# A change to a kernel

A Trainium2 kernel in raw Bass. Each change is traced through the code before it is run; then its result is given, and at the end why.

## The inputs

The reference program's inputs, by name, type and shape:

~~~text
x: float32 [6250, 256]
src: int32 [200000]
dst: int32 [200000]
edge_weight: float32 [200000]
node_vec: float32 [6250]
L0_gnn_gat_w: float32 [256, 256]
L0_gnn_gat_a_src: float32 [4, 64]
L0_gnn_gat_a_tgt: float32 [4, 64]
L0_gnn_gat_b: float32 [256]
L0_gnn_ln_local_g: float32 [256]
L0_gnn_ln_local_b: float32 [256]
L0_gnn_ln_global_g: float32 [256]
L0_gnn_ln_global_b: float32 [256]
L0_gnn_ln2_g: float32 [256]
L0_gnn_ln2_b: float32 [256]
L0_gnn_in_proj_w: float32 [512, 256]
L0_gnn_conv_w: float32 [256, 4]
L0_gnn_conv_b: float32 [256]
L0_gnn_x_proj_w: float32 [48, 256]
L0_gnn_dt_proj_w: float32 [256, 16]
L0_gnn_dt_proj_b: float32 [256]
L0_gnn_A_log: float32 [256, 16]
L0_gnn_D_param: float32 [256]
L0_gnn_out_proj_w: float32 [256, 256]
L0_gnn_wl: float32 [256, 256]
L0_gnn_wg: float32 [256, 256]
L0_gnn_ff1_w: float32 [512, 256]
L0_gnn_ff1_b: float32 [512]
L0_gnn_ff2_w: float32 [256, 512]
L0_gnn_ff2_b: float32 [256]
L0_ffn_Wg: float32 [256, 8]
L0_ffn_bg: float32 [8]
L0_ffn_W1: float32 [8, 256, 512]
L0_ffn_b1: float32 [8, 512]
L0_ffn_W2: float32 [8, 512, 256]
L0_ffn_b2: float32 [8, 256]
~~~

## The kernel

This version passes the check below. Parts that the changes do not touch are left out, as marked.

~~~python
from contextlib import ExitStack
import numpy as np
import concourse.bass as bass
from concourse import mybir
ALU = mybir.AluOpType
ACT = mybir.ActivationFunctionType
F32 = mybir.dt.float32
BF16 = mybir.dt.bfloat16
I32 = mybir.dt.int32
AX_X = mybir.AxisListType.X
RMAX = bass.bass_isa.ReduceOp.max
P = 128
N, D, E = 6250, 256, 200000
NT = -(-N // P)
NP = NT * P
LAST = N - (NT - 1) * P
TG = 7
KD = D // P
NH, FO = 4, 64
ROW = D + NH
SC = 512
NJ = SC // P
ES = -(-E // SC)
NQ = ES + NT - 1
QT = 4
EC = QT * P - (NT - 1)
GU = 4
SRC_HI, SRC_LO = NP // FO, FO
DC = 1564
DB = 34
NS, DR, CONV = 16, 16, 4
TC, RB = 224, 112
TS = TC // RB
# ... lines 34 to 37 left out
NE, HID = 8, 512
HT = HID // P
TOP = 2
RX = D + 1
PR = 2 * P
# ... lines 43 to 50 stand in the diff
def apart(eng, passed):
    eng.sem_inc(passed, 1)
def from_one(nc, *sems):
    for x in sems:
        nc.gpsimd.sem_inc(x, 1)
    nc.all_engine_barrier()
def from_sixteen(sp, w, dram, *sems):
    for n, x in enumerate(sems):
        sp.dma_start(dram["spare"][n], w["iota"][0:16, 0:16]).then_inc(x, 16)
    for x in sems:
        sp.wait_ge(x, 16)
class Slot:
    def __init__(self, i, n):
        self.i, self.n, self.number = i, n, i * BODY + n
    def __add__(self, slots):
        return Slot(self.i, self.n + slots)
    def __sub__(self, slots):
        return Slot(self.i, self.n - slots)
    def of(self, length):
        return self.i * (BODY // length) + self.n // length
class Steps:
    def __init__(self, eng, sem, i=0, per=0, first=1):
        self.eng, self.sem, self.i, self.per, self.n, self.first = eng, sem, i, per, 0, first
    def __call__(self, ins, wait=True):
        self.n += 1
        ins.then_inc(self.sem, 1)
# ... lines 77 to 79 left out
    def wait(self):
        self.eng.wait_ge(self.sem, self.first + self.i * self.per + self.n)
    def end(self):
        assert self.n == self.per, (self.sem, self.n, self.per)
def build(nc, a, out):
    ctx = ExitStack()
    with ctx:
        def keep(name, shape, dt=F32):
            return ctx.enter_context(nc.sbuf_tensor(name, shape, dt))
        held = []
        def sem(name):
            held.append(nc.alloc_semaphore(name=name))
            return held[-1]
        def stage(run, *more):
            run(nc, sem, w, *more)
# ... lines 95 to 98 left out
        w = {
            "iota": keep("iota", [P, 512]), "part": keep("part", [P, 1]), "ident": keep("ident", [P, P]),
            "before": keep("before", [P, P]), "ones": keep("ones", [P, P]),
            "score": keep("score", [P, NT, 2 * NH]),
            "rank": keep("rank", [P, NT], I32), "eps": keep("eps", [P, 1]),
        }
# ... lines 105 to 110 stand in the diff
            "routed_x": nc.dram_tensor("routed_x", [(NE * CAP + 1) * PR, RX], F32).ap(),
            "spare": nc.dram_tensor("spare", [TG, 16, 16], F32).ap(),
            "out": out,
        }
        stage(constants)
        with nc.sbuf_tensor("XN", [P, NT, D], F32) as XN:
            w.update(XN=XN)
            stage(project, a, dram)
# ... lines 119 to 125 stand in the diff
                    nc.sbuf_tensor("taken", [P, NE], F32) as taken, nc.sbuf_tensor("plan", [1, 2, EP], I32) as plan_of:
                w.update(W2=W2, taken=taken, plan=plan_of)
                stage(nodes, a, dram)
                stage(plan, dram)
                stage(experts, a, dram)
def constants(nc, sem, w):
    drawn, step = sem("iota_drawn"), sem("const_step")
    from_one(nc, drawn, step)
    with nc.sbuf_tensor("iota_i", [P, 512], I32) as iota_i, nc.sbuf_tensor("part_i", [P, 1], I32) as part_i, \
            nc.Block() as block:
        @block.gpsimd
        def _(pool):
            nc.gpsimd.iota(iota_i[:], pattern=[[1, 512]], base=0, channel_multiplier=0).then_inc(drawn, 1)
            nc.gpsimd.iota(part_i[:], pattern=[[1, 1]], base=0, channel_multiplier=1).then_inc(drawn, 1)
# ... lines 140 to 143 left out
            done(nc.vector.tensor_copy(w["iota"][:], iota_i[:]))
            done(nc.vector.tensor_copy(w["part"][:], part_i[:]))
            done(nc.vector.memset(w["ones"][:], 1.0))
            done(nc.vector.memset(w["eps"][:], EPS))
            done(nc.vector.tensor_scalar(w["ident"][:], w["iota"][:, 0:P], w["part"][:, 0:1], None, ALU.is_equal))
            done(nc.vector.tensor_scalar(w["before"][:], w["iota"][:, 0:P], w["part"][:, 0:1], None, ALU.is_lt))
def project(nc, sem, w, a, dram):
    loaded = [sem(f"x_loaded{j}") for j in range(TG)]
    w_loaded, scaled, stats, root = sem("gat_w_loaded"), sem("x_scaled"), sem("x_stats"), sem("x_root")
    turned, turned_sb, rows, rows_sb = sem("xn_turned"), sem("xn_turned_sb"), sem("proj_rows"), sem("proj_rows_sb")
    stored = [sem(f"table_stored{j}") for j in range(TG)]
    passed = sem("passed")
    wv, wv_sb, eps_set, kept = sem("score_weights"), sem("score_weights_sb"), sem("eps_set1"), sem("score_kept")
    with ExitStack() as ctx:
        sb = lambda n, s, t=F32: ctx.enter_context(nc.sbuf_tensor(n, s, t))
        ps = lambda n, s: ctx.enter_context(nc.psum_tensor(n, s, F32))
# ... lines 160 to 164 left out
        pT = [ps(f"px_pt{b}", [P, KD, P]) for b in range(2)]
# ... lines 166 to 172 left out
        def _(sp):
# ... lines 174 to 176 left out
            with sp.Fori(0, NT // TG) as i:
                for j in range(TG):
                    sp.wait_ge(scaled, 1 + i * TG)
# ... lines 180 to 211 left out
                nc.vector.tensor_copy(w["score"][:, bass.ds(i * TG, TG), :], TR[:, :, D:]).then_inc(kept, 1)
# ... lines 213 to 224 left out
        def _(pe):
# ... lines 226 to 232 left out
            with pe.Fori(0, NT // TG) as i:
                def turn(j):
                    pe.wait_ge(scaled, 1 + i * TG + j + 1)
                    pe.wait_ge(turned_sb, 1 + i * TG + max(j - 1, 0))
                    for k in range(KD):
                        mm = nc.tensor.transpose(pT[j % 2][:, k, :], XS[:, j, k * P:(k + 1) * P], w["ident"][:])
                    mm.then_inc(turned, 1)
# ... lines 240 to 261 left out
def degrees(nc, sem, w, a, dram):
    loaded, split, hot, hot_used, keyed, stored = (sem(f"deg_{n}") for n in (
        "loaded", "split", "hot", "hot_used", "keyed", "stored"))
    with ExitStack() as ctx:
        sb = lambda n, s, t=F32: ctx.enter_context(nc.sbuf_tensor(n, s, t))
        src, hi_i, lo_i = sb("dg_src", [P, DC], I32), sb("dg_hi", [P, DC], I32), sb("dg_lo", [P, DC], I32)
        hi, lo, iota = sb("dg_hif", [P, DC], BF16), sb("dg_lof", [P, DC], BF16), sb("dg_iota", [P, P], BF16)
# ... lines 269 to 288 left out
            done(nc.vector.tensor_copy(iota[:], w["iota"][:, 0:P]))
# ... lines 290 to 314 left out
def ranks(nc, sem, w, a, dram):
    loaded, turned, part, placed, stored, kept, blank, below, summed, one = (sem(f"rank_{n}") for n in (
        "loaded", "turned", "part", "placed", "stored", "kept", "blank", "below", "summed", "one"))
    with ExitStack() as ctx:
        sb = lambda n, s, t=F32: ctx.enter_context(nc.sbuf_tensor(n, s, t))
        KB, KC, less = sb("rk_kb", [P, NP]), sb("rk_kc", [P, NT]), sb("rk_less", [P, 2, NP], BF16)
        KR, pK = sb("rk_kr", [NT, P]), ctx.enter_context(nc.psum_tensor("rk_pk", [P, NT], F32))
        same, R, RF = sb("rk_same", [P, 2, P]), sb("rk_r", [P, NT, 3]), sb("rk_rf", [P, NT])
        ONE, after, ALL = sb("rk_one", [P, 1], BF16), sb("rk_after", [P, P]), sb("rk_all", [P, NT])
        pC = ctx.enter_context(nc.psum_tensor("rk_pc", [P, NT], F32))
        Z, ZR = sb("rk_blank", [RB, 2 * TS, D]), sb("rk_blank_row", [P, 2, RX])
# ... lines 326 to 338 left out
        def _(pe):
            pe.wait_ge(loaded, 32)
            nc.tensor.transpose(pK[:], KR[:], w["ident"][0:NT, 0:NT]).then_inc(turned, 1)
            pe.wait_ge(one, 2)
            nc.tensor.matmul(pC[:], less[:, 0, 0:P], less[:, 0, 0:NT], start=True, stop=False, skip_group_check=True)
            for t in range(1, NT):
# ... lines 345 to 348 left out
                mm.then_inc(summed, 1)
        @block.vector
        def _(dve):
            done = Steps(dve, part)
            nc.vector.memset(Z[:], 0.0).then_inc(blank, 1)
            nc.vector.memset(ZR[:, :, 0:D], 0.0).then_inc(blank, 1)
            for r in range(2):
                nc.vector.tensor_scalar(ZR[:, r, D:], w["part"][:], float(NP + r * P), None, ALU.add).then_inc(blank, 1)
            nc.vector.memset(R[:, 0, 0:1], 0.0)
            dve.wait_ge(loaded, 32)
            dve.wait_ge(turned, 1 + 1)
# ... lines 360 to 362 left out
            done(nc.vector.tensor_scalar(after[:], w["before"][:], -1.0, 1.0, ALU.mult, ALU.add))
            for t in range(NT):
                k = KC[:, t:t + 1]
                if t:
                    if t >= 2:
                        dve.wait_ge(summed, max(t - 2, 1))
# ... lines 369 to 372 left out
                done(nc.vector.scalar_tensor_tensor(same[:, 0], KB[:, t * P:(t + 1) * P], k, w["before"][:], ALU.is_le,
                                                    ALU.mult, accum_out=R[:, t, 1:2]), wait=False)
# ... lines 375 to 377 left out
            dve.wait_ge(below, NT - 1)
            done(nc.vector.tensor_reduce(RF[:], R[:], AX_X, ALU.add))
            done(nc.vector.tensor_scalar(ALL[:], w["iota"][:, 0:NT], -float(P), float(P * (NT - 1)), ALU.mult, ALU.add))
            done(nc.vector.tensor_tensor(RF[:], RF[:], ALL[:], ALU.add))
            dve.wait_ge(summed, NT - 1)
# ... lines 383 to 385 left out
        def _(pool):
            pool.wait_ge(placed, 1 + 1)
            for t in range(NT):
                pool.indirect_dma_start(
                    out=dram["sorted_x"], in_=w["XN"][:, t, :], in_offset=None,
                    out_offset=bass.IndirectOffsetOnAxis(ap=w["rank"][:, t:t + 1], axis=0)).then_inc(stored, 16)
            pool.wait_ge(stored, 16 * NT)
# ... lines 393 to 406 stand in the diff
        B = NT - 1
        VI, VF, TH = sb("pt_vi", [B, ES], I32), sb("pt_vf", [B, ES]), sb("pt_th", [B, 2])
        LE, BK, AT = sb("pt_le", [B, ES]), sb("pt_bk", [B, 1]), sb("pt_at", [B, 1])
        GE = sb("pt_ge", [B, QT * P])
# ... lines 411 to 416 stand in the diff
        from_one(nc, step, below, turned, picked, most, copied)
        block = ctx.enter_context(nc.Block())
        score, TSC = w["score"], w["tile_score"]
# ... lines 420 to 425 stand in the diff
            done(nc.vector.tensor_reduce(top[:], score[:, :, 0:NH].rearrange("p t h -> p h t"), AX_X, ALU.max))
            dve.wait_ge(loaded, 16)
            done(nc.vector.tensor_copy(VF[:], VI[:]))
            done(nc.vector.tensor_scalar(TH[:, 0:1], w["part"][0:B, 0:1], float(P), float(P), ALU.mult, ALU.add))
            done(nc.vector.tensor_scalar(LE[:], VF[:], TH[:, 0:1], 0.0, ALU.is_lt, ALU.add, accum_out=BK[:]))
            done(nc.vector.tensor_tensor(AT[:], BK[:], w["part"][0:B, 0:1], ALU.add))
            nc.vector.tensor_scalar(GE[:], w["iota"][0:B, :], AT[:, 0:1], None, ALU.is_gt).then_inc(below, 1)
            dve.wait_ge(turned, 1 + 1)
            done(nc.vector.tensor_copy(tile_of[:], pRow[:]))
            done(nc.vector.tensor_scalar(KC[:], pCol[:], -float(P), None, ALU.mult), wait=False)
            for t in range(QT):
                done(nc.vector.tensor_scalar(QC[:, t:t + 1], w["part"][:], float(t * P), None, ALU.add), wait=False)
            done.wait()
            done(nc.vector.tensor_tensor(CC[:], QC[:], pCol[:], ALU.subtract))
# ... lines 440 to 464 stand in the diff
            nc.tensor.matmul(pRow[:], w["ones"][0:B, 0:1], GE[:], start=True, stop=True)
            for t in range(QT):
                mm = nc.tensor.matmul(pCol[:, t:t + 1], GE[:, t * P:(t + 1) * P], w["ones"][0:B, 0:1], start=True,
# ... lines 468 to 478 stand in the diff
            pool.wait_ge(step, 1 + 1)
            nc.gpsimd.partition_all_reduce(top_all[:], top[:], P, RMAX).then_inc(most, 1)
            pool.wait_ge(picked, 1 + 1)
            for t in range(QT):
                for s_, name in ((0, "src"), (1, "dst")):
# ... lines 484 to 503 stand in the diff
        WO, CW, CB = sb("mb_wo", [P, KD, D]), sb("mb_cw", [P, KD, CONV]), sb("mb_cb", [P, KD])
        DTB, DP, A = sb("mb_dtb", [P, KD]), sb("mb_dp", [P, KD]), sb("mb_a", [P, KD, NS])
        AE, SEL = sb("mb_ae", [P, KD, NS]), sb("mb_sel", [3 * 2 * NS, 2 * NS, P], BF16)
        X, XT, XR = sb("mb_x", [RB, TS, D]), sb("mb_xt", [P, KD, TC]), sb("mb_xr", [P, KD, CONV - 1 + TC])
        XC, SZ, DT, U = (sb(f"mb_{n}", [P, 2, KD, TC]) for n in ("xc", "sz", "dt", "u"))
        CV, V, EX, LN, T1 = (sb(f"mb_{n}", [P, KD, TC]) for n in ("cv", "v", "ex", "ln", "t1"))
        MASK = sb("mb_mask", [P, KD, TC], I32)
        PARTS, MID = sb("mb_parts", [3 * 2 * NS, 2, TC], BF16), sb("mb_mid", [2 * NS, TC], BF16)
        REST = sb("mb_rest", [2 * NS, TC])
        DTR = sb("mb_dtr", [BX, TC])
# ... lines 514 to 520 stand in the diff
        ACC = w["ACC"]
        xs = dram["sorted_x"].rearrange("(c r p) d -> c p r d", p=RB, r=TS)
        ys = dram["sorted_y"].rearrange("(c r p) d -> c p r d", p=RB, r=TS)
        block = ctx.enter_context(nc.Block())
        early = lambda v, least: isinstance(v, int) and v < least
# ... lines 526 to 532 left out
        def _(pool):
            half = BODY // 2
            def fill(i, h):
                nc.gpsimd.tensor_copy(IX[:, h], srcT[:, bass.ds(i * BODY + h * half, half), :]).then_inc(s["index"], 1)
            def slot(S):
                b, q, h = S.n % (2 * GU), S.number, S.n // half
                if not early(q, 2 * GU):
                    pool.wait_ge(s["summed"], q - 2 * GU + 1)
# ... lines 541 to 545 left out
                if S.n % half == 0:
                    pool.wait_ge(s["index"], S.i * 2 + h + 1)
# ... lines 548 to 559 left out
        def _(sp):
            fold = lambda n: a[n].rearrange("(k p) n -> p k n", p=P)
            for dst, name in ((WI, "in_proj_wT"), (WP, "x_proj_wT"), (WO, "out_proj_wT"), (CW, "conv_w"), (A, "A_log")):
                sp.dma_start(dst[:], fold(name)).then_inc(s["weights"], 16)
            sp.dma_start(WD[2 * NS:, :], a["dt_proj_wT"]).then_inc(s["weights"], 16)
            for dst, name in ((CB, "conv_b"), (DTB, "dt_proj_b"), (DP, "D_param")):
                sp.dma_start(dst[:], a[name]).then_inc(s["weights"], 16)
            def load(c):
                if not early(c, 1):
                    sp.wait_ge(s["xT"], c)
                at = xs[bass.ds(c, 1)].rearrange("o p r d -> p (o r) d")
                sp.dma_start(X[:], at).then_inc(s["x"], 16)
# ... lines 572 to 583 stand in the diff
            store(NC - 1)
            sp.wait_ge(s["stored"], 16 * NC)
        @block.vector
        def _(dve):
            nc.vector.memset(ACC[:], 0.0).then_inc(s["cleared"], 1)
            nc.vector.memset(EM[:], -3e38).then_inc(s["cleared"], 1)
            for b in range(3):
                q = slice(b * 2 * NS, (b + 1) * 2 * NS)
                nc.vector.tensor_tensor(
# ... lines 593 to 628 stand in the diff
            def scale(p):
                q, n = p.number, p.n
                g, at = n // GU % 2, slice(n % GU * NJ, (n % GU + 1) * NJ)
                dve.wait_ge(s["weight"], p.of(GU) + 1)
                rows = G[g][:, at, 0:D].rearrange("p j (h f) -> p j h f", h=NH)
                nc.vector.tensor_tensor(rows, rows, G[g][:, at, D:].unsqueeze(3).to_broadcast([P, NJ, NH, FO]),
                                        ALU.mult).then_inc(s["scaled"], 1)
            def add(p):
                q = p.number
                k = dve.value_load(tile_of[0:1, bass.ds(q, 1)], min_val=0, max_val=NT - 1)
                at = ACC[:, bass.ds(k, 1), :].rearrange("p o d -> p (o d)")
# ... lines 640 to 646 stand in the diff
                if not early(m, 2):
                    dve.wait_ge(s["h"], (m - 1) * KD)
                nc.vector.tensor_tensor(dB[:, n % 2], U[:, n // NS % 2], pBC[n % 2][:, 0, :].unsqueeze(1).to_broadcast([P, KD, TC]),
                                        ALU.mult).then_inc(s["dB"], 1)
            def scan(p, k):
                m, n = p.number, p.n
                if k == 0:
                    dve.wait_ge(s["dB"], m + 1)
                    dve.wait_ge(s["dA"], m + 1)
                    if not early(m, 2):
                        dve.wait_ge(s["h0"], m - 1)
                nc.vector.tensor_tensor_scan(H[:, n % 2, k, :], dA[:, n % 2, k, :], dB[:, n % 2, k, :],
                                             H0[:, k, n % NS:n % NS + 1], ALU.mult, ALU.add).then_inc(s["h"], 1)
            def read_out(p):
                m, n = p.number, p.n
                dve.wait_ge(s["h"], (m + 1) * KD)
                if not early(m, 2):
# ... lines 664 to 670 stand in the diff
                elif at in (6, 7):
                    dve.wait_ge(s["in_sb"], c + 1)
                    for t in ((0, 1) if at == 6 else (2, 3)):
                        for k in range(KD):
# ... lines 675 to 682 left out
                elif at == 10:
# ... lines 684 to 687 left out
                    nc.vector.tensor_copy(MID[:], REST[:]).then_inc(s["bx_mid"], 1)
                elif at == 11:
                    dve.wait_ge(s["bx_mid"], c + 1)
                    nc.vector.tensor_tensor(PARTS[4 * NS:, b, :], REST[:], MID[:], ALU.subtract).then_inc(s["bx_lo"], 1)
# ... lines 692 to 725 left out
                nc.vector.tensor_tensor(Y[:], Y[:], SZ[:, b], ALU.mult).then_inc(s["gated"], 1)
            def slot(S, last=False):
                n, c = S.n, S.of(NS)
# ... lines 729 to 760 stand in the diff
            run(dve, slot)
            slot(Slot(0, SLOTS), last=True)
            add(Slot(0, SLOTS - 2))
            add(Slot(0, SLOTS - 1))
            give_out(NC - 1, (NC - 1) % 2)
            dve.wait_ge(s["added"], SLOTS)
            nc.vector.tensor_reduce(top[:], EM[:].rearrange("p c h -> p h c"), AX_X, ALU.max).then_inc(s["top"], 1)
            dve.wait_ge(s["all"], 1)
        @block.scalar
# ... lines 770 to 781 stand in the diff
                    act.wait_ge(s["h"], (m - 1) * KD)
                for k in range(KD):
                    ins = nc.scalar.activation(dA[:, n % 2, k, :], DT[:, n // NS % 2, k, :], ACT.Exp,
                                               scale=A[:, k, n % NS:n % NS + 1])
                ins.then_inc(s["dA"], 1)
            def prepare(c, b, at):
                if at == 3:
                    act.wait_ge(s["xT"], c + 1)
                    nc.scalar.copy(XT[:], wide(pM[0])).then_inc(s["xT_sb"], 1)
                elif at == 5:
                    act.wait_ge(s["history"], c + 1)
                    act.wait_ge(s["in"], c + 1)
                    nc.scalar.copy(XR[:, :, CONV - 1:], wide(pM[1])).then_inc(s["in_sb"], 1)
# ... lines 795 to 802 left out
                elif at == 10:
                    act.wait_ge(s["bx"], c + 1)
                    nc.scalar.copy(PARTS[0:2 * NS, b, :], pM[1][0:2 * NS, 0:TC]).then_inc(s["bx_hi"], 1)
                    act.wait_ge(s["bx_rest"], c + 1)
                    nc.scalar.copy(DTR[2 * NS:, :], pM[1][2 * NS:BX, 0:TC]).then_inc(s["dt_row"], 1)
                    act.wait_ge(s["bx_mid"], c + 1)
                    nc.scalar.copy(PARTS[2 * NS:4 * NS, b, :], MID[:]).then_inc(s["bx_mid_sb"], 1)
                elif at == 11:
# ... lines 811 to 815 left out
                    nc.scalar.activation(LN[:], V[:], ACT.Abs).then_inc(s["abs"], 1)
                    act.wait_ge(s["abs"], c + 1)
                    nc.scalar.activation(EX[:], LN[:], ACT.Exp, scale=-1.0).then_inc(s["e"], 1)
                elif at == 12:
                    act.wait_ge(s["e"], c + 1)
                    nc.scalar.activation(LN[:], EX[:], ACT.Ln, bias=1.0).then_inc(s["ln"], 1)
                elif at == 14:
                    act.wait_ge(s["dt"], c + 1)
            def give_out(c, at):
                if at == 3:
                    act.wait_ge(s["o"], c + 1)
                    nc.scalar.copy(O[:], wide(pM[1])).then_inc(s["o_sb"], 1)
                elif at == 5:
                    act.wait_ge(s["oT"], c + 1)
                    if not early(c, 1):
                        act.wait_ge(s["stored"], c * 16)
                    nc.scalar.copy(OR[:], pM[0][0:RB, :].rearrange("p (r d) -> p r d", r=TS)).then_inc(s["oT_sb"], 1)
# ... lines 833 to 839 stand in the diff
                if not early(c, 1):
# ... lines 841 to 848 stand in the diff
            run(act, slot)
            give_out(NC - 1, 3)
            give_out(NC - 1, 5)
# ... lines 852 to 884 stand in the diff
                m, n = p.number, p.n
                if n % NS == 0:
                    pe.wait_ge(s["bx_mid_sb"], p.of(NS) + 1)
                    pe.wait_ge(s["bx_lo"], p.of(NS) + 1)
# ... lines 889 to 894 left out
            def sum_up(p):
                m, n = p.number, p.n
                pe.wait_ge(s["hc"], m + 1)
                if n % NS == 0 and not early(m, NS):
                    pe.wait_ge(s["skip"], p.of(NS) * KD)
                nc.tensor.matmul(pY[:], w["ident"][:], HC[:, n % 2], start=n % NS == 0,
                                 stop=n % NS == NS - 1).then_inc(s["y"], 1)
# ... lines 902 to 940 left out
            def give_out(c, at):
# ... lines 942 to 946 left out
                elif at == 4:
                    pe.wait_ge(s["o_sb"], c + 1)
                    pe.wait_ge(s["xT_sb"], c + 3)
                    for r in range(TS):
                        for k in range(KD):
                            mm = nc.tensor.transpose(pM[0][0:RB, r * D + k * P:r * D + (k + 1) * P],
                                                     O[:, k, r * RB:(r + 1) * RB], w["ident"][:])
                    mm.then_inc(s["oT"], 1)
# ... lines 955 to 962 stand in the diff
                if not early(S.number, 2):
                    gather_sums(S - 2)
# ... lines 965 to 974 stand in the diff
            run(pe, slot)
            sum_up(Slot(0, SLOTS - 1))
            gather_sums(Slot(0, SLOTS - 2))
            gather_sums(Slot(0, SLOTS - 1))
# ... lines 979 to 986 left out
def nodes(nc, sem, w, a, dram):
    s = {n: sem(f"nd_{n}") for n in (
# ... lines 989 to 993 left out
    with ExitStack() as ctx:
        sb = lambda n, s_, t=F32: ctx.enter_context(nc.sbuf_tensor(n, s_, t))
        ps = lambda n, s_: ctx.enter_context(nc.psum_tensor(n, s_, F32))
# ... lines 997 to 1004 left out
        Y = [sb(f"nd_y{b}", [P, TG, D]) for b in range(2)]
# ... lines 1006 to 1008 left out
        X = sb("nd_x", [P, TG, D])
# ... lines 1010 to 1014 left out
        RS, NB = [sb(f"nd_rs{n}", [P, TG]) for n in range(4)], [sb(f"nd_nb{n}", [P, TG]) for n in range(4)]
# ... lines 1016 to 1020 left out
        pT = [ps(f"nd_pt{b}", [P, 4 * P]) for b in range(2)]
        pG = [ps(f"nd_pg{b}", [P, 512]) for b in range(3)]
        pB = [ps(f"nd_pb{b}", [P, 2, D]) for b in range(2)]
        pS = ps("nd_ps", [P, 512])
# ... lines 1025 to 1027 left out
        rows = lambda t, i: t.rearrange("(g j p) d -> g p j d", p=P, j=TG)[i]
# ... lines 1029 to 1128 left out
                nc.vector.tensor_tensor(U[:], U[:], E[:], ALU.add).then_inc(s["added"], 1)
# ... lines 1130 to 1198 left out
                nc.vector.tensor_scalar(U2[i % 2][:, :, D], IDS[:], float(i * GW), None, ALU.add).then_inc(s["id"], 1)
# ... lines 1200 to 1229 left out
            did(nc.vector.tensor_scalar(PRI[:], w["iota"][:, 0:NE], -1.0, float(NE), ALU.mult, ALU.add), wait=False)
            did(nc.vector.tensor_scalar(IDS[:], w["iota"][:, 0:TG], float(P), w["part"][:, 0:1], ALU.mult, ALU.add), wait=False)
# ... lines 1232 to 1234 left out
            did(nc.vector.tensor_scalar(BM[:], w["before"][:], -1.0, None, ALU.add), wait=False)
# ... lines 1236 to 1275 left out
        def _(act):
            def turn_in(i, part):
                for c, (k, src, t) in enumerate(chunks):
# ... lines 1279 to 1286 left out
                    nc.scalar.activation((HLT, HAT)[src][:, k, t * 512:t * 512 + n], pT[u % 2][:, 0:n], ACT.Identity,
                                         bias=b[:, k:k + 1], scale=g[:, k:k + 1]).then_inc(s["turned_sb"], 1)
# ... lines 1289 to 1303 left out
            def second_norm(i, u):
# ... lines 1305 to 1307 left out
                for j in pairs[u]:
                    ins = nc.scalar.activation(U2[i % 2][:, j, 0:D], X[:, j, :], ACT.Identity, bias=NB[3][:, j:j + 1],
                                               scale=RS[3][:, j:j + 1])
# ... lines 1311 to 1320 left out
            def global_norm(i):
                wait(act, "global_stats", i + 1)
                for j in range(TG):
                    ins = nc.scalar.activation(Y[i % 2][:, j, :], Y[i % 2][:, j, :], ACT.Identity, bias=NB[1][:, j:j + 1],
                                               scale=RS[1][:, j:j + 1])
# ... lines 1326 to 1330 left out
            def out_norm(i):
                root(2, slice(0, TG), "out_var", i + 1, "out_root")
                wait(act, "out_stats", i + 1)
                for j in range(TG):
                    ins = nc.scalar.activation(V[:, j, :], V[:, j, :], ACT.Identity, bias=NB[2][:, j:j + 1],
                                               scale=RS[2][:, j:j + 1])
# ... lines 1337 to 1341 left out
            nc.scalar.activation(SL[:], w["tile_score"][:, :, NH:2 * NH], ACT.Exp, bias=M1[:, 0:1], scale=-1.0
                                 ).then_inc(s["slack"], 1)
# ... lines 1344 to 1379 left out
        def _(pe):
# ... lines 1381 to 1444 left out
                        mm = nc.tensor.transpose(pT[n % 2][:, at:at + P], U2[i % 2][:, j, k * P:(k + 1) * P], w["ident"][:])
                mm.then_inc(s["turned"], 1)
            def score(i, u):
# ... lines 1448 to 1487 left out
def plan(nc, sem, w, dram):
    step, blank, ends, stored = sem("pl_step"), sem("pl_blank"), sem("pl_ends"), sem("pl_stored")
    with ExitStack() as ctx:
        sb = lambda n, s, t=F32: ctx.enter_context(nc.sbuf_tensor(n, s, t))
        Z = sb("pl_blank_row", [P, 2, RX])
# ... lines 1493 to 1504 left out
                nc.vector.tensor_scalar(Z[:, r, D:], w["part"][:], float(NP + r * P), None, ALU.add).then_inc(blank, 1)
            done(nc.vector.tensor_scalar(J[:], w["iota"][0:1, 0:CAP], float(PR), None, ALU.mult), wait=False)
            done(nc.vector.scalar_tensor_tensor(CNT[:], w["iota"][0:1, 0:NE], -float(CAP * PR), taken, ALU.mult, ALU.add))
# ... lines 1508 to 1515 left out
            done(nc.vector.scalar_tensor_tensor(BK[:], EO[:], float(CAP), w["iota"][0:1, 0:EP], ALU.mult, ALU.add))
# ... lines 1517 to 1529 left out
def experts(nc, sem, w, a, dram):
    s = {n: sem(f"ex_{n}") for n in ("xT", "xT_sb", "h", "gelu", "y", "y_sb", "noted", "node", "passed", "b2", "asked")}
    loaded, weights = [sem(f"ex_loaded{b}") for b in range(2)], [sem(f"ex_weights{b}") for b in range(2)]
    stored = [sem(f"ex_stored{b}") for b in range(2)]
    with ExitStack() as ctx:
        sb = lambda n, s_, t=F32: ctx.enter_context(nc.sbuf_tensor(n, s_, t))
        ps = lambda n, s_: [ctx.enter_context(nc.psum_tensor(f"{n}{b}", s_, F32)) for b in range(2)]
        X, XT = sb("ex_x", [P, 2, 2, RX]), sb("ex_xt", [P, 2, KD, PR])
        B2 = sb("ex_b2", [P, NE, D])
        W1, B1 = sb("ex_w1", [P, 2, KD, HID]), sb("ex_b1", [P, 2, HT])
        G, Y = sb("ex_g", [P, 2, HT, PR]), sb("ex_y", [P, 2, 2, D])
        NODE, TO = sb("ex_node", [P, 2, 2]), sb("ex_to", [P, 2, 2], I32)
        pX, pH, pY = ps("ex_px", [P, KD, PR]), ps("ex_ph", [P, HT, PR]), ps("ex_py", [P, 2, D])
# ... lines 1543 to 1589 left out
                        mm = nc.tensor.transpose(pX[b][:, k, r * P:(r + 1) * P], X[:, b, r, k * P:(k + 1) * P], w["ident"][:])
# ... lines 1591 to 1687 left out
def layout(i):
# ... lines 1689 to 1691 left out
    dst = np.concatenate([f(i["dst"]), np.full(pad_e, NP - 1, np.int32)])
# ... lines 1693 to 1730 left out
~~~

## The check

Each version is built for the chip and then run in the instruction-level simulator with its race detector on. The run must end, and the outputs must be finite and agree with the reference within bounds. A version can fail by a data race, a semaphore race, a deadlock, NaN or inf, wrong values, a read of memory that it has not written, or a refusal by the build. The simulator fills memory that was never written with NaN and refuses most reads of bytes that still belong to an earlier tile.

## Change 1, to the kernel above

~~~diff
--- before.py
+++ after.py
@@ -43,8 +43,9 @@
 EP = TOP * NT // 2 + NE - 1
 EP += EP % 2
 CAP = -(-(NP + PR) // PR)
-BIG = 1e30
+BIG = 2.0 ** 100
 EPS = 1e-5
+SPREAD = 3 * 2 * NH + 1
 NG = NT // TG
 GW = TG * P
 HW = GW // 2
@@ -105,6 +106,7 @@
         dram = {
             "table": nc.dram_tensor("table", [NP, ROW], F32).ap(),
             "degree": nc.dram_tensor("degree_keys", [NP], F32).ap(),
+            "dst_rows": nc.dram_tensor("dst_rows", [QT * P, SC], BF16).ap(),
             "xn": nc.dram_tensor("xn", [NP, D], F32).ap(),
             "sorted_x": nc.dram_tensor("sorted_x", [NP + 2 * TC, D], F32).ap(),
             "sorted_y": nc.dram_tensor("sorted_y", [NP, D], F32).ap(),
@@ -119,7 +121,7 @@
             stage(degrees, a, dram)
             stage(ranks, a, dram)
         with nc.sbuf_tensor("ACC", [P, NT, ROW], F32) as ACC, nc.sbuf_tensor("emax", [P, NH], F32) as emax, \
-                nc.sbuf_tensor("tile_score", [P, NT, 3 * NH], F32) as tile_score:
+                nc.sbuf_tensor("tile_score", [P, NT, 2 * NH], F32) as tile_score:
             w.update(ACC=ACC, emax=emax, tile_score=tile_score)
             stage(layers, a, dram)
             with nc.sbuf_tensor("W2", [P, NE, HT, D], F32) as W2, \
@@ -393,14 +395,14 @@
 def layers(nc, sem, w, a, dram):
     with ExitStack() as ctx:
         sb = lambda n, s, t=F32: ctx.enter_context(nc.sbuf_tensor(n, s, t))
-        srcT, dstT = sb("eg_src", [P, QT * P, NJ], I32), sb("eg_dst", [P, QT * P, NJ])
+        srcT, parts = sb("eg_src", [P, QT * P, NJ], I32), sb("eg_parts", [P, NT, SPREAD], BF16)
         tile_of = sb("eg_tile", [1, QT * P], I32)
-        pair_tables(nc, sem, w, a, srcT, dstT, tile_of)
-        both_loops(nc, sem, w, a, dram, srcT, dstT, tile_of)
-def pair_tables(nc, sem, w, a, srcT, dstT, tile_of):
+        pair_tables(nc, sem, w, a, dram, srcT, parts, tile_of)
+        both_loops(nc, sem, w, a, dram, srcT, parts, tile_of)
+def pair_tables(nc, sem, w, a, dram, srcT, parts, tile_of):
     loaded, step, below, turned, gathered, picked, most = (sem(f"pt_{n}") for n in (
         "loaded", "step", "below", "turned", "gathered", "picked", "most"))
-    copied = sem("pt_copied")
+    copied, rowed, stored = sem("pt_copied"), sem("pt_rowed"), sem("pt_stored")
     with ExitStack() as ctx:
         sb = lambda n, s, t=F32: ctx.enter_context(nc.sbuf_tensor(n, s, t))
         ps = lambda n, s: ctx.enter_context(nc.psum_tensor(n, s, F32))
@@ -411,6 +413,7 @@
         KC, CC, CI = sb("pt_kc", [P, QT]), sb("pt_cc", [P, QT]), sb("pt_ci", [P, QT], I32)
         QC = sb("pt_qc", [P, QT])
         GI, GF = sb("pt_gi", [P, 2, QT, SC], I32), sb("pt_gf", [P, 2, QT, SC])
+        DR_, REST = sb("pt_rows", [P, QT, SC], BF16), sb("pt_rest", [P, NT, 2 * NH])
         top, top_all = sb("pt_top", [P, NH]), sb("pt_topa", [P, NH])
         pRow, pCol = ps("pt_prow", [1, QT * P]), ps("pt_pcol", [P, QT])
         pT = [ps(f"pt_pt{b}", [P, NJ, P]) for b in range(4)]
@@ -420,6 +423,9 @@
         @block.sync
         def _(sp):
             sp.dma_start(VI[:], a["last_dst"].partition_broadcast(B)).then_inc(loaded, 16)
+            sp.wait_ge(rowed, QT)
+            sp.dma_start(dram["dst_rows"].rearrange("(t p) e -> p t e", p=P), DR_[:]).then_inc(stored, 16)
+            sp.wait_ge(stored, 16)
         @block.vector
         def _(dve):
             done = Steps(dve, step)
@@ -440,25 +446,27 @@
             nc.vector.tensor_copy(CI[:], CC[:]).then_inc(picked, 1)
             dve.wait_ge(most, 1 + 1)
             done(nc.vector.tensor_copy(TSC[:, :, 0:NH], score[:, :, NH:]), wait=False)
-            done(nc.vector.tensor_tensor(TSC[:, :, 2 * NH:], score[:, :, NH:],
+            done(nc.vector.tensor_tensor(REST[:, :, 0:NH], score[:, :, NH:],
                                          top_all[:].unsqueeze(1).to_broadcast([P, NT, NH]), ALU.add))
-            done(nc.vector.scalar_tensor_tensor(TSC[:, :, NH:2 * NH], TSC[:, :, 2 * NH:], 0.2, TSC[:, :, 2 * NH:],
+            done(nc.vector.scalar_tensor_tensor(TSC[:, :, NH:], REST[:, :, 0:NH], 0.2, REST[:, :, 0:NH],
                                                 ALU.mult, ALU.max))
-            done(nc.vector.memset(TSC[:, :, 2 * NH:], BIG))
-            done(nc.vector.tensor_scalar(TSC[:, NT - 1, 2 * NH:], w["part"][:].to_broadcast([P, NH]), float(LAST), BIG,
-                                         ALU.is_lt, ALU.mult))
+            done(nc.vector.tensor_copy(parts[:, :, 0:2 * NH], TSC[:]))
+            done(nc.vector.tensor_tensor(REST[:], TSC[:], parts[:, :, 0:2 * NH], ALU.subtract))
+            done(nc.vector.tensor_copy(parts[:, :, 2 * NH:4 * NH], REST[:]))
+            done(nc.vector.tensor_tensor(REST[:], REST[:], parts[:, :, 2 * NH:4 * NH], ALU.subtract))
+            done(nc.vector.tensor_copy(parts[:, :, 4 * NH:6 * NH], REST[:]))
+            done(nc.vector.memset(parts[:, :, 6 * NH:], BIG))
+            done(nc.vector.tensor_scalar(parts[:, NT - 1, 6 * NH:], w["part"][:], float(LAST), BIG, ALU.is_lt, ALU.mult))
             for t in range(QT):
                 dve.wait_ge(gathered, 2 * 16 * (QT))
                 done(nc.vector.tensor_copy(GF[:, 0, t, :], GI[:, 0, t, :]), wait=False)
                 done(nc.vector.tensor_copy(GF[:, 1, t, :], GI[:, 1, t, :]))
-                done(nc.vector.tensor_scalar(GF[:, 1, t, :], GF[:, 1, t, :], KC[:, t:t + 1], None, ALU.add))
+                nc.vector.tensor_scalar(DR_[:, t, :], GF[:, 1, t, :], KC[:, t:t + 1], None, ALU.add).then_inc(rowed, 1)
             nc.vector.tensor_copy(TH[:, 1:2], TH[:, 0:1]).then_inc(copied, 1)
             for t in range(QT):
-                for s_, dst in ((0, srcT), (1, dstT)):
-                    m = 2 * t + s_
-                    dve.wait_ge(turned, 1 + 2 + m)
-                    nc.vector.tensor_copy(dst[:, t * P:(t + 1) * P, :].rearrange("p q j -> p j q"),
-                                          pT[m % 4][:]).then_inc(copied, 1)
+                dve.wait_ge(turned, 1 + 2 + t)
+                nc.vector.tensor_copy(srcT[:, t * P:(t + 1) * P, :].rearrange("p q j -> p j q"), pT[t % 4][:]
+                                      ).then_inc(copied, 1)
         @block.tensor
         def _(pe):
             pe.wait_ge(below, 1 + 1)
@@ -468,11 +476,9 @@
                                       stop=True, skip_group_check=True)
             mm.then_inc(turned, 1)
             pe.wait_ge(copied, 1 + 1)
-            for m in range(2 * QT):
-                if m >= 4:
-                    pe.wait_ge(copied, 1 + m - 2)
+            for t in range(QT):
                 for j in range(NJ):
-                    mm = nc.tensor.transpose(pT[m % 4][:, j, :], GF[:, m % 2, m // 2, j * P:(j + 1) * P], w["ident"][:])
+                    mm = nc.tensor.transpose(pT[t % 4][:, j, :], GF[:, 0, t, j * P:(j + 1) * P], w["ident"][:])
                 mm.then_inc(turned, 1)
         @block.gpsimd
         def _(pool):
@@ -484,20 +490,23 @@
                     pool.indirect_dma_start(
                         out=GI[:, s_, t, :], out_offset=None, in_=a[name].rearrange("(c e) -> c e", e=SC),
                         in_offset=bass.IndirectOffsetOnAxis(ap=CI[:, t:t + 1], axis=0)).then_inc(gathered, 16)
-def both_loops(nc, sem, w, a, dram, srcT, dstT, tile_of):
+def both_loops(nc, sem, w, a, dram, srcT, parts, tile_of):
     s = {n: sem(f"fl_{n}") for n in (
-        "cleared", "index", "hot", "turned", "turned_sb", "spread", "logit", "shifted", "weight", "scaled", "summed",
+        "cleared", "index", "dst", "away", "hot", "turned", "turned_sb", "spread", "logit", "shifted", "weight", "scaled", "summed",
         "added", "top", "all", "passed",
         "weights", "set", "rate", "x", "xT", "xT_sb", "in", "in_sb", "z_in", "z_sb", "history", "tap", "conv", "xc",
         "bx", "bx_hi", "bx_rest", "bx_mid", "bx_mid_sb", "bx_lo", "dt_row", "dt_in", "v", "abs", "e", "ln", "series",
         "dt", "u", "BC", "dA", "dB", "h", "h0", "hc", "y", "skip", "gated", "o", "o_sb", "oT", "oT_sb", "stored")}
     gathered = [sem(f"fl_gathered{g}") for g in range(2 * GU)]
+    brought = [sem(f"fl_dst{g}") for g in range(4)]
     with ExitStack() as ctx:
         sb = lambda n, s_, t=F32: ctx.enter_context(nc.sbuf_tensor(n, s_, t))
         ps = lambda n, s_: ctx.enter_context(nc.psum_tensor(n, s_, F32))
         IX = sb("el_ix", [P, 2, BODY // 2, NJ], I32)
         G = [sb(f"el_g{g}", [P, GU * NJ, ROW]) for g in range(2)]
-        OH, OHT = sb("el_oh", [P, 2 * GU, NJ, P]), sb("el_oht", [P, 2, NJ, P])
+        OH, OHT = sb("el_oh", [P, 2 * GU, NJ, P]), sb("el_oht", [P, 2, SC], BF16)
+        DST, AWAY = sb("el_dst", [P, 4, SC], BF16), sb("el_away", [P, SC], BF16)
+        LESS, I16, S8 = sb("el_less", [P, 1]), sb("el_ident", [P, P], BF16), sb("el_s8", [P, GU * NJ, 2 * NH])
         Z, L, DM, Q, EM = (sb(f"el_{n}", [P, GU * NJ, NH]) for n in ("z", "l", "dm", "q", "em"))
         top = sb("el_top", [P, NH])
         WI, WP, WD = sb("mb_wi", [P, KD, 2 * D]), sb("mb_wp", [P, KD, BX]), sb("mb_wd", [BX, D])
@@ -514,7 +523,9 @@
         dA, dB, H, HC = (sb(f"mb_{n}", [P, 2, KD, TC]) for n in ("dA", "dB", "h", "hc"))
         H0 = sb("mb_h0", [P, KD, NS])
         Y, O, OR = sb("mb_y", [P, KD, TC]), sb("mb_o", [P, KD, TC]), sb("mb_or", [RB, TS, D])
-        pT, pX, pS = ps("fl_pt", [P, NJ, P]), ps("fl_px", [P, GU * NJ, 3 * NH]), ps("fl_ps", [P, ROW])
+        pT = ctx.enter_context(nc.psum_tensor("fl_pt", [P, 2 * NJ, P], BF16))[:, 0:NJ, :]
+        pX, pS = ps("fl_px", [P, 512]), ps("fl_ps", [P, 512])[:, 0:ROW]
+        pX = pX[:, 0:GU * NJ * SPREAD].rearrange("p (c s) -> p c s", s=SPREAD)
         pBC = [ps(f"fl_pbc{b}", [P, 2, TC]) for b in range(2)]
         pY, pM = ps("fl_py", [P, KD, TC]), [ps(f"fl_pm{b}", [P, 512]) for b in range(2)]
         wide = lambda t: t[:, 0:KD * TC].rearrange("p (k t) -> p k t", k=KD)
@@ -572,12 +583,20 @@
             def store(c):
                 sp.wait_ge(s["oT_sb"], c + 1)
                 sp.dma_start(ys[bass.ds(c, 1)].rearrange("o p r d -> p (o r) d"), OR[:]).then_inc(s["stored"], 16)
+            def rows(p):
+                if not early(p.number, 4):
+                    sp.wait_ge(s["away"], p.number - 3)
+                sp.dma_start(DST[:, p.n % 4, :], dram["dst_rows"][bass.ds(p.number, 1), :].rearrange("o e -> (o e)"
+                             ).partition_broadcast(P)).then_inc(brought[p.n % 4], 16)
             def slot(S):
                 c, at = S.of(NS), S.n % NS
+                rows(S + 4)
                 if at == 2:
                     load(c + 2)
                 if at == 6 and not early(c, 1):
                     store(c - 1)
+            for u in range(4):
+                rows(Slot(0, u))
             load(0)
             load(1)
             run(sp, slot)
@@ -593,36 +612,34 @@
                     SEL[q], w["part"][q, 0:1].unsqueeze(2).to_broadcast([2 * NS, 2 * NS, P]),
                     w["iota"][q, q].unsqueeze(2).to_broadcast([2 * NS, 2 * NS, P]), ALU.is_equal).then_inc(s["set"], 1)
             nc.vector.memset(H0[:], 0.0).then_inc(s["set"], 1)
+            nc.vector.tensor_scalar(LESS[:], w["part"][:], -1.0, None, ALU.mult).then_inc(s["set"], 1)
+            nc.vector.tensor_copy(I16[:], w["ident"][:]).then_inc(s["set"], 1)
             nc.vector.memset(XR[:], 0.0).then_inc(s["set"], 1)
             dve.wait_ge(s["rate"], 1)
             nc.vector.tensor_scalar(A[:], AE[:], -1.0, None, ALU.mult).then_inc(s["set"], 1)
             dve.wait_ge(s["cleared"], 2)
-            dve.wait_ge(s["set"], 6)
-            def hot(p):
-                q, n = p.number, p.n
-                if not early(q, 2 * GU):
-                    dve.wait_ge(s["summed"], q - 2 * GU + 1)
-                nc.vector.tensor_tensor(
-                    OH[:, n % (2 * GU)], w["iota"][:, 0:P].unsqueeze(1).to_broadcast([P, NJ, P]),
-                    dstT[:, bass.ds(q, 1), :].rearrange("p o j -> p (o j)").unsqueeze(2).to_broadcast([P, NJ, P]),
-                    ALU.is_equal).then_inc(s["hot"], 1)
+            dve.wait_ge(s["set"], 8)
             def logits(p):
                 q, n = p.number, p.n
                 g, grp = n // GU % 2, p.of(GU)
                 dve.wait_ge(s["spread"], q + GU)
                 for u in range(GU):
                     dve.wait_ge(gathered[g * GU + u], p.of(2 * GU) * 16 * NJ + 16 * NJ)
-                nc.vector.tensor_tensor(Z[:], G[g][:, :, D:], pX[:, :, 0:NH], ALU.add).then_inc(s["logit"], 1)
+                nc.vector.tensor_reduce(S8[:], pX[:, :, 0:6 * NH].rearrange("p c (s v) -> p c v s", v=2 * NH), AX_X, ALU.add
+                                        ).then_inc(s["logit"], 1)
                 yield
-                dve.wait_ge(s["logit"], grp * 4 + 1)
+                dve.wait_ge(s["logit"], grp * 5 + 1)
+                nc.vector.tensor_tensor(Z[:], G[g][:, :, D:], S8[:, :, 0:NH], ALU.add).then_inc(s["logit"], 1)
+                yield
+                dve.wait_ge(s["logit"], grp * 5 + 2)
                 nc.vector.scalar_tensor_tensor(L[:], Z[:], 0.2, Z[:], ALU.mult, ALU.max).then_inc(s["logit"], 1)
                 yield
-                dve.wait_ge(s["logit"], grp * 4 + 2)
-                nc.vector.tensor_tensor(DM[:], L[:], pX[:, :, NH:2 * NH], ALU.subtract).then_inc(s["logit"], 1)
-                nc.vector.scalar_tensor_tensor(Q[:], pX[:, :, 2 * NH:], -BIG, L[:], ALU.add, ALU.add
-                                               ).then_inc(s["logit"], 1)
+                dve.wait_ge(s["logit"], grp * 5 + 3)
+                nc.vector.tensor_tensor(DM[:], L[:], S8[:, :, NH:], ALU.subtract).then_inc(s["logit"], 1)
+                nc.vector.scalar_tensor_tensor(Q[:], pX[:, :, 6 * NH:].to_broadcast([P, GU * NJ, NH]), -BIG, L[:], ALU.add,
+                                               ALU.add).then_inc(s["logit"], 1)
                 yield
-                dve.wait_ge(s["logit"], grp * 4 + 4)
+                dve.wait_ge(s["logit"], grp * 5 + 5)
                 nc.vector.tensor_scalar(DM[:], DM[:], 0.0, None, ALU.min).then_inc(s["shifted"], 1)
                 nc.vector.tensor_tensor(EM[:], EM[:], Q[:], ALU.max)
                 yield
@@ -640,7 +657,7 @@
                 if not early(q, 1):
                     dve.wait_ge(s["added"], q)
                 dve.wait_ge(s["summed"], q + 1)
-                nc.vector.tensor_tensor(at, at, pS[:], ALU.add).then_inc(s["added"], 1)
+                nc.vector.tensor_tensor(at, at, pS, ALU.add).then_inc(s["added"], 1)
             def inflow(p):
                 m, n = p.number, p.n
                 dve.wait_ge(s["BC"], m + 1)
@@ -664,7 +681,6 @@
                     dve.wait_ge(s["y"], m - 1)
                 nc.vector.tensor_tensor(HC[:, n % 2], H[:, n % 2], pBC[n % 2][:, 1, :].unsqueeze(1).to_broadcast([P, KD, TC]),
                                         ALU.mult).then_inc(s["hc"], 1)
-                nc.vector.tensor_copy(H0[:, :, n % NS], H[:, n % 2, :, TC - 1]).then_inc(s["h0"], 1)
             def prepare(c, b, at):
                 if at == 5:
                     nc.vector.tensor_copy(XR[:, :, 0:CONV - 1], XR[:, :, TC:TC + CONV - 1]).then_inc(s["history"], 1)
@@ -729,32 +745,29 @@
                 at, b = n % NS, n // NS % 2
                 if at == 1 and not early(c, 1) and not last:
                     give_out(c - 1, 1 - b)
-                if not last:
-                    hot(S + GU)
                 if not early(S.number, 1):
                     read_out(S - 1)
-                parts = logits(S) if n % GU == 0 and not last else None
-                if parts:
-                    next(parts)
+                steps = logits(S) if n % GU == 0 and not last else None
+                if steps:
+                    next(steps)
                 if not last:
                     scan(S, 0)
-                if parts:
-                    next(parts)
+                if steps:
+                    next(steps)
                 if not last:
                     scan(S, 1)
-                if parts:
-                    next(parts)
+                if steps:
+                    next(steps)
                 if not early(S.number, 3):
                     add(S - 3)
-                if parts:
-                    next(parts)
+                if steps:
+                    next(steps)
+                    next(steps)
                 if not early(S.number, 1):
                     scale(S - 1)
                 if not last:
                     prepare(c + 1, 1 - b, at)
                     inflow(S + 1)
-            for u in range(GU):
-                hot(Slot(0, u))
             for at in range(NS):
                 prepare(0, 0, at)
             inflow(Slot(0, 0))
@@ -770,12 +783,28 @@
         def _(act):
             act.wait_ge(s["weights"], 144)
             nc.scalar.activation(AE[:], A[:], ACT.Exp).then_inc(s["rate"], 1)
+            act.wait_ge(s["set"], 8)
+            def one_hot(p):
+                q, n = p.number, p.n
+                act.wait_ge(brought[n % 4], p.of(4) * 16 + 16)
+                if not early(q, 1):
+                    act.wait_ge(s["hot"], q)
+                nc.scalar.activation(AWAY[:], DST[:, n % 4, :], ACT.Abs, bias=LESS[:, 0:1]).then_inc(s["away"], 1)
+                if not early(q, 2):
+                    act.wait_ge(s["turned"], q - 1)
+                    act.wait_ge(s["spread"], q - 1)
+                act.wait_ge(s["away"], q + 1)
+                nc.scalar.activation(OHT[:, n % 2, :], AWAY[:], ACT.Relu, bias=1.0, scale=-1.0).then_inc(s["hot"], 1)
             def keep_turned(p):
                 q, n = p.number, p.n
                 act.wait_ge(s["turned"], q + 1)
-                if not early(q, 2):
-                    act.wait_ge(s["spread"], q - 1)
-                nc.scalar.copy(OHT[:, n % 2], pT[:]).then_inc(s["turned_sb"], 1)
+                if not early(q, 2 * GU):
+                    act.wait_ge(s["summed"], q - 2 * GU + 1)
+                nc.scalar.copy(OH[:, n % (2 * GU)], pT).then_inc(s["turned_sb"], 1)
+            def keep_last(p):
+                m, n = p.number, p.n
+                act.wait_ge(s["h"], (m + 1) * KD)
+                nc.scalar.copy(H0[:, :, n % NS], H[:, n % 2, :, TC - 1]).then_inc(s["h0"], 1)
             def decay(p):
                 m, n = p.number, p.n
                 if not early(m, 2):
@@ -833,7 +862,10 @@
             def slot(S):
                 n, c = S.n, S.of(NS)
                 at, b = n % NS, n // NS % 2
-                keep_turned(S + GU)
+                if not early(S.number, 1):
+                    keep_last(S - 1)
+                one_hot(S + GU)
+                keep_turned(S + (GU - 1))
                 if n % GU == 0:
                     act.wait_ge(s["shifted"], S.of(GU) + 1)
                     nc.scalar.activation(G[n // GU % 2][:, :, D:], DM[:], ACT.Exp).then_inc(s["weight"], 1)
@@ -841,8 +873,10 @@
                     give_out(c - 1, at)
                 prepare(c + 1, 1 - b, at)
                 decay(S + 1)
-            for u in range(GU):
-                keep_turned(Slot(0, u))
+            one_hot(Slot(0, 0))
+            for u in range(1, GU):
+                one_hot(Slot(0, u))
+                keep_turned(Slot(0, u - 1))
             for at in range(NS):
                 prepare(0, 0, at)
             decay(Slot(0, 0))
@@ -852,33 +886,34 @@
         @block.tensor
         def _(pe):
             pe.wait_ge(s["weights"], 144)
-            pe.wait_ge(s["set"], 6)
+            pe.wait_ge(s["set"], 8)
             def turn(p):
                 q, n = p.number, p.n
                 pe.wait_ge(s["hot"], q + 1)
                 if not early(q, 1):
                     pe.wait_ge(s["turned_sb"], q)
                 for j in range(NJ):
-                    mm = nc.tensor.transpose(pT[:, j, :], OH[:, n % (2 * GU), j, :], w["ident"][:])
+                    mm = nc.tensor.transpose(pT[:, j, :], OHT[:, n % 2, j * P:(j + 1) * P], I16[:])
                 mm.then_inc(s["turned"], 1)
             def spread(p):
                 q, n = p.number, p.n
-                pe.wait_ge(s["turned_sb"], q + 1)
+                pe.wait_ge(s["hot"], q + 1)
                 if n % GU == 0 and not early(q, GU):
-                    pe.wait_ge(s["logit"], p.of(GU) * 4)
+                    pe.wait_ge(s["logit"], p.of(GU) * 5)
                 k = pe.value_load(tile_of[0:1, bass.ds(q, 1)], min_val=0, max_val=NT - 1)
                 for j in range(NJ):
-                    mm = nc.tensor.matmul(pX[:, n % GU * NJ + j, :], OHT[:, n % 2, j, :],
-                                          w["tile_score"][:, bass.ds(k, 1), :].rearrange("p o c -> p (o c)"),
+                    mm = nc.tensor.matmul(pX[:, n % GU * NJ + j, :], OHT[:, n % 2, j * P:(j + 1) * P],
+                                          parts[:, bass.ds(k, 1), :].rearrange("p o c -> p (o c)"),
                                           start=True, stop=True, skip_group_check=True)
                 mm.then_inc(s["spread"], 1)
             def gather_sums(p):
                 q, n = p.number, p.n
                 pe.wait_ge(s["scaled"], q + 1)
+                pe.wait_ge(s["turned_sb"], q + 1)
                 if not early(q, 1):
                     pe.wait_ge(s["added"], q)
                 for j in range(NJ):
-                    mm = nc.tensor.matmul(pS[:], OH[:, n % (2 * GU), j, :], G[n // GU % 2][:, n % GU * NJ + j, :],
+                    mm = nc.tensor.matmul(pS, OH[:, n % (2 * GU), j, :], G[n // GU % 2][:, n % GU * NJ + j, :],
                                           start=j == 0, stop=j == NJ - 1)
                 mm.then_inc(s["summed"], 1)
             def copies(p):
@@ -955,8 +990,8 @@
             def slot(S):
                 n, c = S.n, S.of(NS)
                 at, b = n % NS, n // NS % 2
+                turn(S + (GU - 1))
                 spread(S + (GU - 1))
-                turn(S + GU)
                 copies(S + 1)
                 if not early(S.number, 1):
                     sum_up(S - 1)
@@ -965,10 +1000,9 @@
                 if not early(c, 1):
                     give_out(c - 1, at)
                 prepare(c + 1, 1 - b, at)
-            turn(Slot(0, 0))
-            for u in range(1, GU):
+            for u in range(GU - 1):
                 turn(Slot(0, u))
-                spread(Slot(0, u - 1))
+                spread(Slot(0, u))
             for at in range(NS):
                 prepare(0, 0, at)
             copies(Slot(0, 0))
~~~

### Trace

1. Hunks in order.
   - Constants: `BIG = 2.0 ** 100`, `SPREAD` = 25.
   - DRAM gains `dst_rows` [512, 512] bf16. `tile_score` narrows from 12 to 8 columns.
   - `layers`: `dstT` goes and `parts` [P, 49, 25] bf16 arrives.
   - `pair_tables`: new semaphores `rowed` and `stored`, new buffers `DR_` and `REST`, an SP store, a three-way bf16 split, and 4 turns in place of 8.
   - `both_loops`: semaphores `dst`, `away`, `brought[4]`; buffers `DST`, `AWAY`, `LESS`, `I16`, `S8`; `OHT` and `pT` become bf16; `pX` and `pS` take a full bank each.
   - SP gains `rows`. DVE loses `hot` and the `H0` copy, and `logits` has five steps. ACT gains `one_hot` and `keep_last`. PE reorders `turn` and `spread`.

2. Space. The loops lose 8192 (`dstT`), 2048 (`OHT`) and 784 (`tile_score`) bytes per partition. They gain 2450 + 4096 + 1024 + 4 + 256 + 512, so the need shrinks. `pair_tables` gains 4096 + 1568 + 2450 and loses 8192 + 784, also a shrink. PSUM: `pT` is 8·128·2 = 2048 bytes, and `pX`, `pS`, two `pBC`, `pY` and two `pM` bring the total to 8 banks of 8. The `pX` view uses 16·25 = 400 of 512 words.

3. `pair_tables` order. Is `DR_` complete before the store? Four `tensor_scalar` instructions increment `rowed`, and it is not in `from_one`, so `sp.wait_ge(rowed, QT)` needs all four. `sp.wait_ge(stored, 16)` holds SP until the rows are in DRAM, before the later loop reads them. The dropped `copied` wait guarded reuse of `pT[m % 4]`; with t = 0..3 no buffer repeats. `turned` starts at 1, reaches 2 with `pCol`, and transpose t makes it 3 + t, which equals `1 + 2 + t`.

4. The split. `parts` columns 0:8, 8:16 and 16:24 hold the high, middle and low parts of `TSC`; each `done` waits before the next read. Column 24 is memset to `BIG`, then the last tile is masked. All 25 columns are written. 2^100 is exact in bf16, so `pX` minus `BIG` is exactly 0 on a match. The reduce view `"p c (s v) -> p c v s"` with v = 8 adds columns v, 8 + v and 16 + v, matching that layout.

5. Does bf16 spoil the one-hot? Row values are integers: 0..127 are exact, those outside stay below 0 or at least 128 after rounding. `AWAY` is zero only on equality and otherwise at least 1, so `Relu(1 - away)` gives 1 or 0. OHT has nodes on partitions and edge j·128 + p on the free axis, the order `srcT` uses.

6. DST ring. `rows(p)` for p ≥ 4 waits `away >= p - 3`, which is the count after `one_hot(p-4)`. `one_hot(p)` waits `brought[p % 4]` for 16·(p//4) + 16. For p = 5: `away` ≥ 2, `brought[1]` ≥ 32. The increments of p + 4 cannot start before ACT has passed the wait for p. With 28 chunks of 16 states (6272/224), the last slot is 447; `rows` and `one_hot` both reach 451, below 512. The exact `run` is left out; its form is taken from the visible tails.

7. `AWAY` and `OHT`. `AWAY` is rewritten after `hot >= q`, and read after `away >= q + 1`. `OHT[n % 2]` is rewritten after `turned` and `spread` reach q - 1, so both readers of q - 2 are finished. `LESS` and `I16` are covered by `set >= 8`: 3 + 1 + 1 + 1 + 1 + 1 = 8, and `A` depends only on `rate`, which ACT gives before its wait.

8. Prologue by hand. ACT: oh0, oh1, kt0, oh2, kt1, oh3, kt2. PE: turn0, spread0, turn1, spread1, turn2, spread2. turn1 needs `turned_sb` 1 from kt0, which follows oh1; oh2 needs `turned` and `spread` 1; oh3 needs 2 and 2, available once kt0 let turn1 through. No cycle.

9. Middle slot S. `one_hot(S+4)` needs `spread` S + 3, that is `spread(S+2)` in PE slot S - 1. If S + 2 is a multiple of 4, that waits for the five `logit` increments from DVE slot S - 2, which need `spread(S+1)` from PE slot S - 2. `keep_turned(S+3)` needs `turn(S+3)`, first in PE slot S, fed by `one_hot(S+3)` and `keep_turned(S+2)` from ACT slot S - 1; its `summed >= S - 4` comes from PE slot S - 3. `keep_last(S-1)` needs the scan of DVE slot S - 1, whose `dA` came in ACT slot S - 2. Every dependence points backwards. At the end `spread(448)` asks `logit` 560 = 112·5, met by slot 444.

10. `H` and `H0`. Can scan(m) overwrite `H[n % 2]` while ACT copies scan(m-2)? It waits `h0 >= m - 1`, so `keep_last(m-2)` has finished. `h0` formerly also stood behind the `HC` multiply on DVE. Is that read still ordered? Before scan(m), `read_out(m-1)` waits `h >= m·KD`, and scan(m-1) was issued after the multiply of m - 2 on the FIFO engine. The column scan(16) reads came from `keep_last(0)`, within `h0 >= 15`.

11. `logits`: increments S8, Z, L, DM, Q make 5. Waits 1, 2, 3, 5 precede the matching reads. Five yields meet five `next` calls, so `shifted` is issued in the group's slot. `pX` is rewritten only after `logit` 5·group, so the PE never writes that bank during a DVE read. Each DVE instruction takes at most one PSUM input.

12. Operand legality. The Trainium skill's PSUM page says transposes write the input dtype; `OHT`, `I16` and `pT` are all bf16, in aligned runs of 128. ScalarE may read bf16 PSUM. `pT` is rewritten after `turned_sb >= q`, and `gather_sums` now waits `turned_sb >= q + 1` for `OH`. `OH` reuse waits `summed >= q - 7`, which moved from DVE `hot` to ACT `keep_turned`, the engine that now writes it.

13. Weighing. The riskiest new access is the `H0` copy moved to ACT, closed by `act.wait_ge(s["h"], (m + 1) * KD)` and the scan's `h0 >= m - 1`. Next is the DST ring, closed by `away`. No fault was met; what remains is a builder rule or an unseen line. The forecast is a pass.

Verdict before the run: it passes the check (chance of passing: 82 in 100).

### Result

The version passed the check. It also gave the right result on a Trainium2 chip.

## Why change 1 passed

A near version read memory that it had not written, or went out of bounds:

~~~text
RuntimeError: Attempt to read data for sbuf tensor el_less (id: 81) accessed memory that's uninitialized
~~~

From that version to this one:

~~~diff
--- before.py
+++ after.py
@@ -784,4 +784,5 @@
             act.wait_ge(s["weights"], 144)
             nc.scalar.activation(AE[:], A[:], ACT.Exp).then_inc(s["rate"], 1)
+            act.wait_ge(s["set"], 8)
             def one_hot(p):
                 q, n = p.number, p.n
~~~

ScalarE's first `one_hot` reads `LESS` through `bias=LESS[:, 0:1]`, and VectorE writes it with an increment on `set`. VectorE reaches that write only after clearing `ACC` and `EM`, filling `SEL` in three instructions and clearing `H0`.

By the code, the new line `act.wait_ge(s["set"], 8)` keeps this right. The increments are three for `SEL` and one each for `H0`, `LESS`, `I16`, `XR` and `A`: eight, so the wait needs them all.

Its place matters too. The last increment, on `A`, stands behind `dve.wait_ge(s["rate"], 1)`, and ScalarE gives `rate` just before its own wait. No cycle forms.

The near version differs by that line alone. There `one_hot(Slot(0, 0))` waits only for `brought[0]`, which says that the `DST` row has landed and nothing about `LESS`; its `hot` wait is skipped by `early`. The message names `el_less` as uninitialized, which is that buffer. It does not name the instruction, but the `Abs` activation is the only printed reader of `LESS`. The rule is in the skill pages: engines run in parallel and meet only through semaphores. The near version on a chip: not run.

The trace in hindsight. The forecast was right. Step 7 decided it: it counts `set` to 8, covers `LESS`, and notes that ScalarE gives `rate` before it waits. The near version's message confirms that this wait is needed. Step 13 ranked the `H0` copy as the riskiest access instead; its closing lines do hold.

Step 9 is false in "Every dependence points backwards": `keep_turned(S+3)` waits for `turn(S+3)` of the same slot S. That turn needs only `one_hot(S+3)` and `keep_turned(S+2)` from slot S - 1, so no cycle follows.

Steps 6 and 9 inferred the slot range up to 447 from the visible tails, because `run` is left out, as step 6 says. The pass settles the open doubt about a builder rule for this build.

To carry over. When an engine takes up a new constant that another engine writes during setup, check that a wait or a barrier orders the reading engine's first use after that write, and that the writer's count does not depend on something the reader gives only after its wait.
